# A change to a kernel

A Trainium2 kernel in raw Bass. Each change is traced through the code before it is run; then its result is given, and at the end why.

## The inputs

From the reference program:

~~~python
kernel_name = 'mk_seq_postln_d2_jaxref_r8_f2ff04'
~~~

The reference program's inputs, by name, type and shape:

~~~text
L0_attn_x: float32 [2, 1024, 128]
L0_attn_Wq: float32 [128, 128]
L0_attn_bq: float32 [128]
L0_attn_Wk: float32 [128, 128]
L0_attn_bk: float32 [128]
L0_attn_Wv: float32 [128, 1024]
L0_attn_bv: float32 [1024]
L0_attn_gamma: float32 [128]
L0_attn_beta: float32 [128]
L0_ffn_w1_w: float32 [512, 128]
L0_ffn_w1_s: float32 [512]
L0_ffn_w2_w: float32 [512, 128]
L0_ffn_w2_s: float32 [512]
L0_ffn_h1_w: float32 [512, 512]
L0_ffn_h1_s: float32 [512]
L0_ffn_h2_w: float32 [512, 512]
L0_ffn_h2_s: float32 [512]
L0_ffn_w3_w: float32 [128, 512]
L0_ffn_w3_s: float32 [128]
L1_attn_Wq: float32 [128, 128]
L1_attn_Wk: float32 [128, 128]
L1_attn_Wv: float32 [128, 128]
L1_attn_conv_q: float32 [128, 4]
L1_attn_conv_k: float32 [128, 4]
L1_attn_conv_v: float32 [128, 4]
L1_attn_Wb: float32 [128, 4]
L1_attn_fir_short: float32 [4, 32, 3]
L1_attn_fir_long: float32 [4, 32, 31]
L1_attn_Wg: float32 [128, 4]
L1_attn_bg: float32 [4]
L1_attn_Wl: float32 [128, 12]
L1_attn_bl: float32 [12]
L1_attn_log_temp: float32 [4]
L1_attn_rms_w: float32 [32]
L1_attn_Wo: float32 [128, 128]
L1_ffn_k0: bool [256, 512]
L1_ffn_k1: bool [512, 512]
L1_ffn_k2: bool [512, 128]
L1_ffn_s0: float32 []
L1_ffn_s1: float32 []
L1_ffn_s2: float32 []
~~~

## The kernel

This version passes the check below. Parts that the changes do not touch are left out, as marked.

~~~python
import concourse.bass as bass
from concourse import mybir
from contextlib import ExitStack
F32, F32R, BF16, U8 = mybir.dt.float32, mybir.dt.float32r, mybir.dt.bfloat16, mybir.dt.uint8
ALU = mybir.AluOpType
ACT = mybir.ActivationFunctionType
AX = mybir.AxisListType
P = 128
D = 128
B, S = 2, 1024
NT = B * S // P
GT = 512
GROUPS = B * S // GT
H0 = 8
NH = B * H0
# ... lines 16 to 20 left out
C = 32
CONV, FIRS, FIRL = 4, 3, 31
class Chain:
    def __init__(self, engine, semaphore, base=0):
        self.engine, self.semaphore, self.base, self.n = engine, semaphore, base, 0
# ... lines 26 to 35 left out
def build(nc, dr, out_dram):
    x_dram = dr["L0_attn_x"]
    q_scratch = nc.dram_tensor("q_scratch", (B, P, 3, S), F32, kind="Internal").ap()
    k_scratch = nc.dram_tensor("k_scratch", (B, P, 3, S), F32, kind="Internal").ap()
    with ExitStack() as ctx:
        program(nc, dr, out_dram, x_dram, q_scratch, k_scratch, ctx)
def program(nc, dr, out_dram, x_dram, q_scratch, k_scratch, ctx):
# ... lines 43 to 46 left out
    ps = ctx.enter_context(nc.psum_tensor("ps", [P, 8, 512], F32))
# ... lines 48 to 57 left out
    bc = prep[:].rearrange("p (b c n e) -> p b c n e", b=B, c=4, n=8)
# ... lines 59 to 61 left out
    head_ones, eye32 = sb("head_ones", [P, P]), sb("eye32", [P, C])
# ... lines 63 to 86 left out
    MAXB, RINGB, PVB = 0, 4, 7
# ... lines 88 to 95 left out
    qst, kst = sb("qst", [P, STACKS, S], F32R), sb("kst", [P, STACKS, S], F32R)
# ... lines 97 to 99 left out
    one, bv_all = sb("one", [1, P]), sb("bv_all", [P, P])
    vp = sb("vp", [P, NH, 8, 32])
    prob = sb("prob", [P, PROBS, S])
# ... lines 103 to 125 left out
    XCOLS = S + CONV - 1
# ... lines 127 to 138 left out
    inv_flat = sb4("inv_flat", [P, B, 3, C * C])
    tT0 = sb4("tT0", [P, 32, 2 * C])
    fir_diag = sb4("fir_diag", [P, TAPS, C])
    mt = tT0[:].rearrange("p a x -> p (a x)").rearrange("p (b c n e) -> p b c n e", b=B, c=4, n=8)
    state = sb4("state", [P, 33, B, C])
    filtered = sb4("filtered", [P, 2, 4, GT])
    ka = sb4("ka", [P, NT, 4, 2, C])
    vk = sb4("vk", [P, NT, 4, 2, C])
    low = sb4("low", [P, 4, NT, C])
    sb4("below_x4", [P, 2 * S])
    xf = sb4("xf", [P, GT])
    x_hi, x_lo = sb4("x_hi4", [P, B, XCOLS], F32R), sb4("x_lo4", [P, B, XCOLS], F32R)
    kq = sb4("kq", [P, 2, B * S])
    vpad = sb4("vpad", [P, B, S + FIRL - 1])
    ks, qs = kq[:, 0, :], kq[:, 1, :]
    rn = xn[:].rearrange("p a n d -> p a (n d)")
    lp, tp, prod = (inv_flat[:, :, i].rearrange("p b (i e) -> p b i e", i=C) for i in range(3))
    filtered_tok = filtered[:].rearrange("p k h (n g e) -> p k g n h e", n=4, g=4)
    blend = low[:].rearrange("p h (a n) e -> p (h a) (n e)", a=1)
    osq, oT = (vk[:, 8 * i:8 * i + 4].rearrange("p n h a e -> p (n h a e)").rearrange("p (i t) -> p i t", i=2) for i in range(2))
    mv3, st63, rs3 = mv, st6, rs
    u_blocks = low[:].rearrange("p h n e -> p (h n e)").rearrange("p (n h d e) -> p n h d e", n=8, h=4, d=2)
    low_dram = nc.dram_tensor("low_dram", (B, 4, 8, 4, C, C), F32, kind="Internal").ap()
    inv_dram = nc.dram_tensor("inv_dram", (B, 4, 8, 4, C, C), F32, kind="Internal").ap()
    def uw(b, r, n, h):
        o = (4 * n + h) * 64
        return inv_flat[r, b].rearrange("p i e -> p (i e)")[:, o:o + 64]
    def rows(ap, g):
        return ap[:, GT * g:GT * g + GT]
    def v_rows(g):
        return vpad[:, g // 2, FIRL - 1 + GT * (g % 2):FIRL - 1 + GT * (g % 2) + GT]
    def heads(ap):
        return ap.rearrange("p (n h e) -> p n h e", h=4, e=C)
    def per_head(ap):
        return ap.rearrange("p n (h o) -> p n h o", o=1).broadcast_to([P, ap.shape[1], 4, C])
    FINAL = (0, 2, 1, 3)
    sub.close()
    blocks = ExitStack()
    def sb_blocks(name, shape, dt=F32):
        return blocks.enter_context(nc.sbuf_tensor(name, shape, dt))
    sb_blocks("below_state", [P, LIVE + 6 * C * C + 2 * C * C + TAPS * C + C])
    tT1 = sb_blocks("tT1", [P, 32, 2 * C])
    sb_blocks("below_kd", [P, C + 4 * S + 4 * S + 4 * S + 2 * S + C])
    kd0 = sb_blocks("kd0", [P, 8, 4, 2, 2, C])
    kd1 = sb_blocks("kd1", [P, 8, 4, 2, 2, C])
    blocks.close()
    tT, kd = (tT0, tT1), (kd0, kd1)
    last_stage = ExitStack()
    def sb5(name, shape, dt=F32):
        return last_stage.enter_context(nc.sbuf_tensor(name, shape, dt))
    sb5("live", [P, LIVE])
    h_hi, h_lo = sb5("h_hi5", [P, 2, FB, GT], F32R), sb5("h_lo5", [P, 2, FB, GT], F32R)
    y_feat = sb5("y_feat5", [P, GT])
    mv4, st64, rs4 = sb5("mv4", [P, GROUPS, 4, 2]), sb5("st64", [P, GROUPS, 4, 6]), sb5("rs4", [P, GROUPS, 4])
    x_lo_flat, wc_flat = x_lo[:].rearrange("p b c -> p (b c)"), wc_parts[:].rearrange("p a i k c -> p (a i k c)")
# ... lines 194 to 200 stand in the diff
        def sem_first(name):
            first_sems.append(sem(name))
            return first_sems[-1]
        x_in = [sem_first(f"x_in{g}") for g in range(GROUPS)]
        ln_weights_in, qk_weights_in, wv_in = sem_first("ln_weights_in"), sem_first("qk_weights_in"), sem_first("wv_in")
        qk_bias_in = sem_first("qk_bias_in")
        bv_in, bv_summed, bv_psum, bv_spread = sem_first("bv_in"), sem_first("bv_summed"), sem_first("bv_psum"), sem_first("bv_spread")
        ident_ready, ones_set, ones_in = sem_first("ident_ready"), sem_first("ones_set"), sem_first("ones_in")
        x_stats_ready, x_rstd_ready, xn_ready = sem_first("stats_ready"), sem_first("rstd_ready"), sem_first("xn_ready")
        xnT_psum, xnT_ready, wv_summed = sem_first("xnT_psum"), sem_first("xnT_ready"), sem_first("wv_summed")
        q_psum, k_psum, v_psum = sem_first("q_psum"), sem_first("k_psum"), sem_first("v_psum")
        q_hi, k_hi, q_lo, k_lo, v_ready = sem_first("q_hi"), sem_first("k_hi"), sem_first("q_lo"), sem_first("k_lo"), sem_first("v_ready")
        first_rows_stored = sem_first("first_rows_stored")
        splits_stored = [sem_first(f"splits_stored{g}") for g in range(GROUPS)]
        stack_in = [sem_first(f"stack_in{p}") for p in range(STACKS)]
        max_psum, max_done = sem_first("max_psum"), sem_first("max_done")
        shift_split, shift_in = sem_first("shift_split"), [sem_first("shift_in0"), sem_first("shift_in1")]
        ring_psum, ring_done = sem_first("ring_psum"), sem_first("ring_done")
        pv_done, folded_ready, out_divided, out_added = sem_first("pv_done"), sem_first("folded_ready"), sem_first("out_divided"), sem_first("out_added")
        dve_step, pool_step = sem("dve_step"), sem("pool_step")
        masks_ready, cleared = sem("masks_ready"), sem("cleared")
        padded, temp_exp = sem("padded"), sem("temp_exp")
        T_BANK, V_BANK = (4, 5, 4, 4), 7
        Q_BANK, K_BANK = (0, 2, 5, 5), (1, 3, 6, 6)
        BV_BANK = 6
        EARLY = 2 * DK0
        def score_step(u, m):
            return 4 * (u + 1) + LAG + m
        def pv_step(u, m):
            return score_step(u, m) + PV_LAG + (u % 2 == 0 and m == 0)
        def shift_step(u):
            return 4 * (u + 1) + 2
        LAST = pv_step(UNITS - 1, 3)
        ring = {}
        for step in range(LAST + 1):
            for u in range(UNITS):
                if shift_step(u) == step:
                    ring["shift", u] = len(ring)
                for m in range(4):
                    if score_step(u, m) == step:
                        ring["score", u, 2 * m] = len(ring)
                        ring["score", u, 2 * m + 1] = len(ring)
        ring_order = sorted(ring, key=ring.get)
        def half_of(columns, half):
            return columns.rearrange("p (j a c) -> p a j c", a=2, c=P)[:, half]
        stats1_ready, rstd1_ready, x1_ready = sem("ln1_stats"), sem("ln1_rstd"), sem("x1_ready")
        stats2_ready, rstd2_ready, x2_ready = sem("ln2_stats"), sem("ln2_rstd"), sem("x2_ready")
        x1T_psum, x1T_hi, x1T_lo = sem("x1T_psum"), sem("x1T_hi"), sem("x1T_lo")
        gate_psum, up_psum = sem("gate_psum"), sem("up_psum")
        gate_silu, h_ready = sem("silu_done"), sem("h_ready")
        hid2_psum = sem("hid_psum")
        hi2_ready, lo2_ready = sem("h_hi_ready"), sem("h_lo_ready")
        y2_psum, y2_scaled, y2T_psum, y2_added = sem("y_psum"), sem("y_scaled"), sem("yT_psum"), sem("y_added")
        again = iter(first_sems)
# ... lines 255 to 271 left out
        tT_zeroed, state_zeroed, kd_zeroed, kd_in = sem4("tT_zeroed"), sem4("state_zeroed"), sem4("kd_zeroed", 2), sem4("kd_in", 2)
# ... lines 273 to 275 left out
        uw_psum, uw_ready, mg_psum, m_ready, g_ready, b_psum, b_ready = (
            sem4("uw_psum"), sem4("uw_ready"), sem4("mg_psum"), sem4("m_ready"), sem4("g_ready"), sem4("b_psum"), sem4("b_ready"))
# ... lines 278 to 293 left out
        def _(sp):
# ... lines 295 to 330 left out
            for r in (48, 112):
                sp.dma_start(kst[r:r + 2, :, :].bitcast(F32), ones_row.rearrange("p (o t) -> p o t", o=1).broadcast_to([2, STACKS, S])).then_inc(ones_in, 16)
# ... lines 333 to 339 left out
            def load_ffn_weights(i):
# ... lines 341 to 343 left out
                elif i < 11:
# ... lines 345 to 350 left out
            for h in range(NH):
# ... lines 352 to 366 left out
                if h == 7:
                    for i, n in enumerate(CONVS):
                        sp.dma_start(wqkv[:, i, :], dr[f"L1_attn_W{n}"]).then_inc(w4_in, 16)
                        sp.dma_start(tap_rows[:, i, :], dr[f"L1_attn_conv_{n}"].rearrange("(o c) k -> o (c k)", o=1).broadcast_to([P, P * CONV])).then_inc(w4_in, 16)
# ... lines 371 to 374 left out
                if h == 8:
# ... lines 376 to 378 left out
                    for dst, name, n in ((gate_bias[:, 0:4], "bg", 4), (gate_bias[:, 4:16], "bl", 12), (temp[:], "log_temp", 4)):
                        sp.dma_start(dst, dr["L1_attn_" + name].rearrange("(o n) -> o n", o=1).broadcast_to([P, n])).then_inc(w4_in, 16)
# ... lines 381 to 393 left out
            for i in range(3):
                sp.dma_start(s_in[:, i:i + 1], dr[f"L1_ffn_s{i}"].rearrange("(o n) -> o n", o=1).broadcast_to([P, 1])).then_inc(signs_in, 16)
            for b in range(B):
# ... lines 397 to 426 left out
        def place_u(engine_copy, eng, b, chunks):
            eng.wait_ge(uw_ready, 4 * b + 4)
# ... lines 429 to 436 left out
        def invert(engine, eng, link, b):
            eng.wait_ge(low_in[b], 16)
            for j in range(C - 1):
                n, m = j + 1, C - 1 - j
                part = prod[:, b, 0:n, 0:m]
                link(engine.tensor_tensor(part, lp[:, b, j + 1:C, j:j + 1].rearrange("p i o -> p o i").broadcast_to([P, n, m]),
                                          tp[:, b, 0:n, j:j + 1].broadcast_to([P, n, m]), ALU.mult))
# ... lines 444 to 451 left out
        def times_beta(engine, eng, g):
            for i, ready, done in ((0, vtok_ready, vb_ready), (1, ktok_ready, kb_ready)):
                eng.wait_ge(ready, g + 1)
                for n in range(4):
                    t = 4 * g + n
                    src = vtok[:, t, :].rearrange("p (h e) -> p h e", h=4) if i == 0 else ka[:, t, :, 0, :]
                    last = engine.tensor_tensor(vk[:, t, :, i, :], src,
                                                gates[:, t, 0:4].rearrange("p (h o) -> p h o", o=1).broadcast_to([P, 4, C]), ALU.mult)
                last.then_inc(done[g // 2], 1)
        def triangles_times_beta(engine, eng, g):
            eng.wait_ge(tri_masked, g + 1)
            t = 4 * g
            for h in range(4):
                tri = low[:, h, t:t + 4, :]
                last = engine.tensor_tensor(tri, tri, gates[:, t:t + 4, h:h + 1].broadcast_to([P, 4, C]), ALU.mult)
            last.then_inc(low_ready[g // 2], 1)
        @block.scalar
        def _(act):
# ... lines 470 to 587 left out
            for g in range(GROUPS):
                for i in range(3):
                    act.wait_ge(conv_psum, 3 * g + i + 1)
                    dst = (rows(ks, g), rows(qs, g), v_rows(g))[i]
# ... lines 592 to 606 left out
            def clear_keys(b):
                nc.scalar.copy(kd[b][:].rearrange("p n h a d e -> p (n h a d e)"), zero[:].broadcast_to([P, 32 * 4 * C])).then_inc(kd_zeroed[b], 1)
# ... lines 609 to 612 left out
            def copy_filtered(k):
                act.wait_ge(fir_psum, 2 - k)
                for h in range(4):
                    nc.scalar.copy(filtered[:, k, h, :], ps[:, FIR_BANK[k] + h, :]).then_inc(fir_copied, 1)
            def copy_filtered_tokens(k):
                for h in range(4):
                    act.wait_ge(fir_tok_psum, 4 * (1 - k) + h + 1)
                    nc.scalar.copy(filtered[:, k, h, :], ps[:, FIR_BANK[k] + h, :]).then_inc(fir_tok_ready, 1)
            def copy_uw(b):
                act.wait_ge(uw_psum, b + 1)
                for k in range(4):
                    nc.scalar.copy(inv_flat[:, b].rearrange("p i e -> p (i e)")[:, 512 * k:512 * k + 512],
                                   ps[:, UW_BANK[b] + k, :]).then_inc(uw_ready, 1)
            def copy_b(b):
                act.wait_ge(b_psum, b + 1)
                for c in range(4):
                    last = nc.scalar.copy(bc[:, b, c], ps[:, B_BANK[b] + c // 2, :].rearrange("p (n d e) -> p n d e", d=2, e=C)[:, :, c % 2, :])
# ... lines 630 to 710 left out
        def _(pool):
# ... lines 712 to 749 left out
            def finish_head(h):
                pool.wait_ge(folded_ready, 2 * h + 2)
                f = folded[:, h % 2]
                link(nc.gpsimd.tensor_tensor(att[:], f[:, :, 0:DK0], rsum[:].rearrange("p (m o) -> p m o", o=1).broadcast_to([P, 8, DK0]), ALU.mult))
# ... lines 754 to 777 left out
            def make_masks(h):
                q = slice(32 * h, 32 * h + 32)
                link(nc.gpsimd.memset(head_ones[q, q], 1.0))
                link(nc.gpsimd.tensor_copy(eye32[q, :], ident[q, q]))
# ... lines 782 to 805 left out
                    link(make_masks(0))
            for g in range(3):
                rstd2(g, stats1_ready, rstd1_ready, mv, rs)
            finish_head(NH - 2)
            finish_head(NH - 1)
            pool.wait_ge(out_added, NH)
            for h in range(1, 3):
                link(make_masks(h))
            make_masks(3).then_inc(masks_ready, 1)
            pool.wait_ge(masks_ready, 1)
            rstd2(3, stats1_ready, rstd1_ready, mv, rs)
            rstd2(0, stats2_ready, rstd2_ready, mv2, rs2)
            pool.wait_ge(cleared, 1)
            link(nc.gpsimd.memset(xf[:, 0:2 * (CONV - 1)], 0.0))
            for b in range(B):
                link(nc.gpsimd.tensor_copy(x_hi[:, b, 0:CONV - 1], xf[:, 0:CONV - 1]))
                link(nc.gpsimd.tensor_copy(x_lo[:, b, 0:CONV - 1], xf[:, 0:CONV - 1]))
            nc.gpsimd.memset(vpad[:, :, 0:FIRL - 1], 0.0).then_inc(padded, 1)
            for g in range(1, GROUPS):
                rstd2(g, stats2_ready, rstd2_ready, mv2, rs2)
            pool.wait_ge(y2T_psum, GROUPS)
            link(nc.gpsimd.memset(zero[:], 0.0))
            link(nc.gpsimd.memset(tT0[:], 0.0))
            nc.gpsimd.memset(tT1[:], 0.0).then_inc(tT_zeroed, 1)
            start_inverse(nc.gpsimd, link, 0)
            pool.wait_ge(rest_in, 16 * 7)
            eye = eye32[:].rearrange("p (o e) -> p o e", o=1)
            nc.gpsimd.tensor_tensor(fir_diag[:, 0:FIRL, :], eye.broadcast_to([P, FIRL, C]),
                                    fir_l[:].rearrange("p (t o) -> p t o", o=1).broadcast_to([P, FIRL, C]), ALU.mult)
            nc.gpsimd.tensor_tensor(fir_diag[:, FIRL:TAPS, :], eye.broadcast_to([P, FIRS, C]),
                                    fir_s[:].rearrange("p (t o) -> p t o", o=1).broadcast_to([P, FIRS, C]), ALU.mult).then_inc(diag_ready, 1)
            nc.gpsimd.tensor_scalar(wo1[:], wo1[:], rmsw[:, 0:1], None, ALU.mult).then_inc(wo_scaled, 1)
            for g in range(2):
                pool.wait_ge(beta_ready, g + 1)
                times_beta(nc.gpsimd, pool, g)
                triangles_times_beta(nc.gpsimd, pool, g)
            pool.wait_ge(signs_in, 16 * 6)
            link(nc.gpsimd.tensor_scalar(s_sign[:, 0:2], s_in[:, 0:2], 0.0, 2.0, ALU.is_ge, ALU.mult))
            link(nc.gpsimd.tensor_scalar(s_sign[:, 0:2], s_sign[:, 0:2], -1.0, None, ALU.add))
            link(nc.gpsimd.tensor_tensor(s_out[:, 0:2], s_in[:, 0:2], s_sign[:, 0:2], ALU.mult))
            link(nc.gpsimd.tensor_scalar(s_out[:, 2:3], s_in[:, 2:3], 8.0, None, ALU.mult))
            link(nc.gpsimd.tensor_tensor(s_out[:, 2:3], s_out[:, 2:3], s_out[:, 0:1], ALU.mult))
            link(nc.gpsimd.tensor_tensor(s_out[:, 2:3], s_out[:, 2:3], s_out[:, 1:2], ALU.mult))
            link(nc.gpsimd.tensor_scalar(s_twice[:], s_sign[:, 1:2], 2.0, None, ALU.mult))
            link(nc.gpsimd.memset(s_neg[:], -1.0))
            nc.gpsimd.tensor_tensor(s_neg[:, 0:1], s_neg[:, 1:2], s_sign[:, 1:2], ALU.mult).then_inc(scalars_ready, 1)
            invert(nc.gpsimd, pool, link, 0)
            for b in range(B):
                pool.wait_ge(low_stored[b], 64)
            nc.gpsimd.memset(low[:], 0.0).then_inc(low_zeroed, 1)
            pool.wait_ge(mix_done, 1)
            pool.wait_ge(g_ready, 1)
            for g in FINAL:
                last = nc.gpsimd.tensor_tensor(vtok[:, 4 * g:4 * g + 4, :].rearrange("p n (h e) -> p n h e", h=4),
# ... lines 860 to 870 stand in the diff
                nc.gpsimd.tensor_tensor(v4, v4, filtered_tok[:, 1, g], ALU.add).then_inc(local_ready, 1)
            def rstd(i, stats, mvt, rst, ready):
                g = FINAL[i]
                pool.wait_ge(stats, i + 1)
                link(nc.gpsimd.tensor_scalar(rst[:, g, :], mvt[:, g, :, 1], LN_EPS, None, ALU.add))
                nc.gpsimd.tensor_tensor(rst[:, g, :], rst[:, g, :], neg_half[:, 0:4], ALU.pow).then_inc(ready, 1)
            for i in range(3):
                rstd(i, stats_ready, mv3, rs3, rstd_ready)
            rstd(3, stats_ready, mv3, rs3, rstd_ready)
            for i in range(GROUPS):
                rstd(i, stats5_ready, mv4, rs4, rstd5_ready)
        @block.vector
        def _(dve):
            link = Chain(dve, dve_step)
            def row_stats(g, ready, st, mvt):
                if ready is stats1_ready:
                    dve.wait_ge(out_added, 4 * g + 4)
                for n in range(4):
                    last = nc.vector.bn_stats(st[:, g, n, :], X[:, 4 * g + n, :])
                link(last)
                for n in range(4):
                    last = nc.vector.bn_aggr(mvt[:, g, n, :], st[:, g, n, :])
                last.then_inc(ready, 1)
            def normalise_rows2(g, rstd, ready, mvt, rst):
                dve.wait_ge(rstd, g + 1)
                for n in range(4):
                    tile = X[:, 4 * g + n, :]
                    last = nc.vector.tensor_scalar(tile, tile, mvt[:, g, n, 0:1], rst[:, g, n:n + 1], ALU.subtract, ALU.mult)
                last.then_inc(ready, 1)
            def split_x1(g):
                dve.wait_ge(x1T_hi, g + 1)
                nc.vector.tensor_tensor(x1t_lo[:], ps[:, 1, :], x1t_hi[:].bitcast(F32), ALU.subtract).then_inc(x1T_lo, 1)
            def gate_up(g, o):
                dve.wait_ge(gate_silu, 4 * g + o + 1)
                dve.wait_ge(up_psum, 4 * g + o + 1)
                nc.vector.scalar_tensor_tensor(hf[:, o, :], ps[:, 4 + o, :], ffn_scale[:, 1, o:o + 1], hf[:, o, :],
                                               ALU.mult, ALU.mult).then_inc(h_ready, 1)
            def rest(g, layer, o):
                dve.wait_ge(hi2_ready, 12 * g + 4 * layer + o + 1)
                nc.vector.tensor_tensor(h2_lo[:, layer, o, :], hf[:, o, :], h2_hi[:, layer, o, :].bitcast(F32), ALU.subtract).then_inc(lo2_ready, 1)
            def add_y(g):
                dve.wait_ge(y2T_psum, g + 1)
                x4 = X[:, 4 * g:4 * g + 4, :].rearrange("p n d -> p (n d)")
                nc.vector.tensor_tensor(x4, x4, ps[:, 7, :], ALU.add).then_inc(y2_added, 1)
            def split_x(g):
                dve.wait_ge(xhi_ready, g + 1)
                cols = slice(CONV - 1 + GT * (g % 2), CONV - 1 + GT * (g % 2) + GT)
                nc.vector.tensor_tensor(x_lo[:, g // 2, cols], ps[:, 0, :], x_hi[:, g // 2, cols].bitcast(F32), ALU.subtract).then_inc(xlo_ready, 1)
            def square(g, i):
                dve.wait_ge(silu_done, 3 * g + i + 1)
                if g >= 1:
                    dve.wait_ge(ss_psum, 2 * g - 1 + i)
                t = rows((ks, qs)[i], g)
                nc.vector.tensor_tensor(sq[:, i, :], t, t, ALU.mult).then_inc(sq_ready, 1)
            def normalise(g, i):
                dve.wait_ge(rn_ready, 2 * g + i + 1)
                t = rows((ks, qs)[i], g)
                nc.vector.tensor_tensor(t, t, rn[:, i, :], ALU.mult).then_inc(normed, 1)
            def gate_logits(g):
# ... lines 930 to 934 left out
                nc.vector.tensor_tensor(gates[:, n4, 4:8], gp[:, :, 4:8], bias[:, :, 0:4].broadcast_to([P, 4, 4]), ALU.add)
                link(nc.vector.tensor_tensor(mixw[:, n4, :], gp[:, :, 8:20], bias[:, :, 4:16].broadcast_to([P, 4, 12]), ALU.add))
                for j in range(3):
                    last = nc.vector.tensor_tensor(mixw[:, n4, j:12:3], mixw[:, n4, j:12:3],
                                                   temp[:].rearrange("p (o h) -> p o h", o=1).broadcast_to([P, 4, 4]), ALU.mult)
# ... lines 940 to 943 left out
                nc.vector.tensor_tensor(logits, logits, gm.rearrange("p (a o) -> p a o", o=1).broadcast_to([P, 16, 3]),
# ... lines 945 to 950 left out
            def masks(g):
                dve.wait_ge(tri_psum, g + 1)
                n4 = slice(4 * g, 4 * g + 4)
                def mask4(m):
                    return m[:].rearrange("p (a o e) -> p a o e", a=1, o=1).broadcast_to([P, 4, 4, C])
# ... lines 956 to 990 left out
            def values(g):
                b, half = g // 2, g % 2
                dve.wait_ge(v_psum, g + 1)
                nc.vector.tensor_tensor(vp[:, 8 * b:8 * b + 8, 4 * half:4 * half + 4, 0:DK0],
                                        ps[:, V_BANK, :].rearrange("p (t h e) -> p h t e", t=4, e=DK0),
                                        bv_all[:].rearrange("p (h o e) -> p h o e", o=1, e=DK0).broadcast_to([P, 8, 4, DK0]), ALU.add).then_inc(v_ready, 1)
# ... lines 997 to 1008 left out
            def row_max(u, j):
# ... lines 1010 to 1013 left out
                pair = ps[:, MAXB + 2 * (s % 2):MAXB + 2 * (s % 2) + 2, :].rearrange("p c t -> p (c t)")
                nc.vector.tensor_reduce(nmx[:, u % 2, j:j + 1], pair, AX.X, ALU.max, negate=True).then_inc(max_done, 1)
# ... lines 1016 to 1072 left out
                if g >= 1:
                    normalise_rows2(g - 1, rstd2_ready, x2_ready, mv2, rs2)
                rest(g, 2, 0)
                if g + 1 < GROUPS:
                    split_x1(g + 1)
                else:
                    split_x(0)
                for o in range(1, FB):
                    rest(g, 2, o)
                if g + 1 < GROUPS:
                    gate_up(g + 1, 0)
                    gate_up(g + 1, 1)
            dve.wait_ge(temp_exp, 1)
            dve.wait_ge(w4_in, 16 * W4_LOADS)
            gate_logits(0)
            split_x(1)
            square(0, 0)
            add_y(GROUPS - 1)
            square(0, 1)
            dve.wait_ge(y2_added, GROUPS)
            row_stats(GROUPS - 1, stats2_ready, st62, mv2)
            gate_sigmoids(0)
            normalise(0, 0)
            normalise_rows2(GROUPS - 1, rstd2_ready, x2_ready, mv2, rs2)
            normalise(0, 1)
            start_inverse(nc.vector, link, 1)
            for g in range(1, GROUPS):
                gate_logits(g)
                if g + 1 < GROUPS:
                    split_x(g + 1)
                square(g, 0)
                square(g, 1)
                if g == 1:
                    dve.wait_ge(masks_ready, 1)
                masks(g - 1)
                if g >= 3:
                    triangles_times_beta(nc.vector, dve, g - 1)
                    times_beta(nc.vector, dve, g - 1)
                gate_sigmoids(g)
                normalise(g, 0)
                normalise(g, 1)
            masks(3)
            triangles_times_beta(nc.vector, dve, 3)
            times_beta(nc.vector, dve, 3)
            dve.wait_ge(gates_exp, GROUPS)
            logits = mixw[:].rearrange("p n (h j) -> p (n h) j", j=3)
            gs = gsum[:].rearrange("p n h -> p (n h)")
            nc.vector.tensor_scalar(keep_local[:], gates[:, :, 4:8], -1.0, 1.0, ALU.mult, ALU.add)
            link(nc.vector.tensor_reduce(gs, logits, AX.X, ALU.add))
            link(nc.vector.reciprocal(gs, gs))
            link(nc.vector.tensor_tensor(gs, gs, keep_local[:].rearrange("p n h -> p (n h)"), ALU.mult))
            nc.vector.tensor_tensor(logits, logits, gs.rearrange("p (a o) -> p a o", o=1).broadcast_to([P, 4 * NT, 3]),
                                    ALU.mult).then_inc(mix_done, 1)
            invert(nc.vector, dve, link, 1)
# ... lines 1127 to 1135 stand in the diff
                last.then_inc(m_ready, 1)
                for c in range(4):
                    q = qs[:, S * b:S * b + S].rearrange("p (n c t) -> p c n t", n=8, c=4)[:, c]
                    last = nc.vector.tensor_tensor(q, q, product(c, 1), ALU.subtract)
                last.then_inc(g_ready, 1)
            def weigh(i):
                g = FINAL[i]
                n4 = slice(4 * g, 4 * g + 4)
                for k in range(2):
                    part = filtered_tok[:, k, g]
                    last = nc.vector.tensor_tensor(part, part, per_head(mixw[:, n4, 2 - k:12:3]), ALU.mult)
                last.then_inc(weighted, 1)
            place_u(nc.vector.tensor_copy, dve, 0, (2, 3))
            transitions(0)
            dve.wait_ge(fir_tok_ready, 8)
            weigh(0)
            weigh(1)
            weigh(2)
            weigh(3)
            dve.wait_ge(signs_in, 16 * 6)
            nc.vector.tensor_tensor(sw0[:], k0[:, 0, :], k0[:, 1, :], ALU.subtract)
            place_u(nc.vector.tensor_copy, dve, 1, (2, 3))
            transitions(1)
            def blend_global(i):
                g = FINAL[i]
                dve.wait_ge(o_psum, i // 2 + 1)
                for a in range(2):
                    src = ps[:, 4 + 2 * (i // 2):6 + 2 * (i // 2), 256 * a + P * (i % 2):256 * a + P * (i % 2) + P]
                    last = nc.vector.tensor_tensor(heads(blend[:, g, :])[:, :, 2 * a:2 * a + 2, :], src.rearrange("p k (n e) -> p n k e", e=C),
                                                   per_head(gates[:, 4 * g:4 * g + 4, 4:8])[:, :, 2 * a:2 * a + 2, :], ALU.mult)
                last.then_inc(gated, 1)
            def blend_local(i):
                g = FINAL[i]
                dve.wait_ge(gated, i + 1)
                dve.wait_ge(local_ready, i + 1)
                nc.vector.tensor_tensor(blend[:, g, :], blend[:, g, :], vtok[:, 4 * g:4 * g + 4, :].rearrange("p n d -> p (n d)"), ALU.add).then_inc(blended, 1)
            def sum_squares(i):
                g = FINAL[i]
                dve.wait_ge(osq_ready, i + 1)
                nc.vector.tensor_reduce(oss[:, g, :], osq[:, i % 2, :].rearrange("p (a e) -> p a e", e=C), AX.X, ALU.add).then_inc(oss_ready, 1)
            def scale_o(i):
                g = FINAL[i]
                dve.wait_ge(ors_ready, i + 1)
                b3 = blend[:, g, :].rearrange("p (a e) -> p a e", e=C)
                nc.vector.tensor_tensor(b3, b3, ors[:, g, :].rearrange("p (a o) -> p a o", o=1).broadcast_to([P, 16, C]), ALU.mult).then_inc(o_scaled, 1)
            def add_y4(i):
                g = FINAL[i]
                dve.wait_ge(y_psum, i + 1)
                x4 = X[:, 4 * g:4 * g + 4, :].rearrange("p n d -> p (n d)")
                nc.vector.tensor_tensor(x4, x4, ps[:, Y4_BANK, :], ALU.add).then_inc(y4_added, 1)
            def statistics(i, added, st, mvt, ready):
                g = FINAL[i]
                dve.wait_ge(added, i + 1)
                for n in range(4):
                    last = nc.vector.bn_stats(st[:, g, n, :], X[:, 4 * g + n, :])
                link(last)
                for n in range(4):
                    last = nc.vector.bn_aggr(mvt[:, g, n, :], st[:, g, n, :])
                last.then_inc(ready, 1)
            def normalise_rows(i, rstd, mvt, rst, ready):
# ... lines 1196 to 1222 left out
            dve.wait_ge(b_ready, B)
            for j in range(STEPS):
                added = bc[:, :, j % 4, j // 4, :]
                if j == 0:
                    nc.vector.tensor_copy(state[:, 1], added).then_inc(state_ready, 1)
                else:
                    dve.wait_ge(state_psum, j)
                    nc.vector.tensor_tensor(state[:, j + 1], ps[:, j % 2, 0:B * C].rearrange("p (b e) -> p b e", b=B), added,
# ... lines 1231 to 1292 left out
        def _(pe):
# ... lines 1294 to 1466 left out
            def row_scores(u, j):
# ... lines 1468 to 1475 left out
                nc.tensor.matmul(ps[:, bank + 1, :], qst[64:112, p, P * k:P * k + P], kst[64:112, p, GT:S],
# ... lines 1477 to 1588 left out
                    triangles(g - 1)
                conv(g, 2)
                if g >= 1:
                    k_to_tokens(g - 1)
                sums(g, 1)
            v_to_tokens(GROUPS - 1)
            triangles(GROUPS - 1)
            k_to_tokens(GROUPS - 1)
            def filter_values(k, taps):
                for t in taps:
                    for i in range(16):
                        h, g = i % 4, (i + i // 4) % 4
                        f = slice(32 * h, 32 * h + 32)
                        off = GT * (g % 2) + (0, FIRL - FIRS)[k] + t
                        last = nc.tensor.matmul(ps[32 * g:32 * g + 32, FIR_BANK[k] + h, :], fir_diag[f, (0, FIRL)[k] + t, :], vpad[f, g // 2, off:off + GT],
                                                start=(t == 0), stop=(t == (FIRL, FIRS)[k] - 1), skip_group_check=True)
                return last
            def filtered_to_tokens(k):
                for h in range(4):
                    pe.wait_ge(fir_copied, 4 * (1 - k) + h + 1)
                    for n in range(4):
                        last = nc.tensor.transpose(ps[:, FIR_BANK[k] + h, P * n:P * n + P], filtered[:, k, h, P * n:P * n + P], ident[:])
                    last.then_inc(fir_tok_psum, 1)
            pe.wait_ge(diag_ready, 1)
            pe.wait_ge(att_ready, GROUPS)
            filter_values(1, range(FIRS)).then_inc(fir_psum, 1)
            pe.wait_ge(ktok_ready, GROUPS)
            pe.wait_ge(ln_done, 2 * GROUPS)
            pe.wait_ge(gates_biased, GROUPS)
            filter_values(0, range(8))
            filtered_to_tokens(1)
            filter_values(0, range(8, FIRL)).then_inc(fir_psum, 1)
            def pair(p):
                return slice(64 * p, 64 * p + 64)
            def times_inverse(b):
                pe.wait_ge(inv_in[b], 4 * 16)
                pe.wait_ge(vb_ready[b], 2)
                pe.wait_ge(kb_ready[b], 2)
                for n in range(8):
                    for h in range(4):
                        for p in range(2):
                            r = pair(p)
                            last = nc.tensor.matmul(ps[r, UW_BANK[b] + n // 2, (4 * (n % 2) + h) * 64:(4 * (n % 2) + h) * 64 + 64], tT[b][r, 8 * h + n, :],
                                                    vk[r, 8 * b + n, h].rearrange("p a e -> p (a e)"), start=True, stop=True)
                last.then_inc(uw_psum, 1)
            def inputs_of_state(b):
                pe.wait_ge(u_placed, 2 * b + 2)
                for n in range(8):
                    for p in range(2):
                        r = pair(p)
                        for h in range(4):
                            last = nc.tensor.matmul(ps[32 * h:32 * h + 32, B_BANK[b] + p, 2 * C * n:2 * C * n + 2 * C],
                                                    ka[r, 8 * b + n, h, 0, :], u_blocks[r, n, h].rearrange("p d e -> p (d e)"), start=True, stop=True)
                last.then_inc(b_psum, 1)
            def transition_products(b):
                pe.wait_ge(kd_in[b], 4 * 16)
                for n in range(8):
                    pe.wait_ge(uw_ready, 4 * b + n // 2 + 1)
# ... lines 1647 to 1653 stand in the diff
                o = 256 * (h // 2) + P * b + C * (n % 4)
                return 4 + 2 * (n // 4) + h % 2, slice(o, o + C)
            def begin_outputs(b, n, pairs_of_heads=(0, 1)):
                for h in range(2 * pairs_of_heads[0], 2 * pairs_of_heads[-1] + 2):
                    bank, cols = o_place(b, n, h)
                    for p in range(2):
                        r = pair(p)
                        last = nc.tensor.matmul(ps[r, bank, cols], kd[b][r, n, h, 1].rearrange("p d e -> p (d e)"), uw(b, r, n, h)[:, 0:32],
                                                start=(b == 0 and n % 4 == 0 and h < 2), stop=False, skip_group_check=True)
                return last
            pe.wait_ge(fir_tok_ready, 4)
            def keep_busy(bank, n):
                for _ in range(n):
                    nc.tensor.matmul(ps[:, bank, :], sw1[:, 0, 0:P], sw1[:, 1, :], start=True, stop=True)
            pe.wait_ge(signs_ready, 1)
            keep_busy(7, 4)
            filtered_to_tokens(0)
            times_inverse(0)
            pe.wait_ge(fir_tok_ready, 8)
# ... lines 1673 to 1687 stand in the diff
                begin_outputs(0, n)
            pe.wait_ge(state_zeroed, 1)
            def o_region(b, n, c, h):
                bank, cols = o_place(b, n, h)
                return ps[32 * c:32 * c + 32, bank, cols]
            def outputs(n, i):
                for b in range(B):
                    for h in range(4):
                        f, c = slice(32 * h, 32 * h + 32), (h + i) % 4
                        last = nc.tensor.matmul(o_region(b, n, c, h), qs[f, chunk(8 * b + n, c)], state[f, 4 * n + c, b, :], start=False,
                                                stop=True, skip_group_check=True)
                return last
            pe.wait_ge(g_ready, B)
            pe.wait_ge(m_ready, B)
            pe.wait_ge(b_ready, B)
            def o_to_features(i, tiles):
                g = FINAL[i]
                pe.wait_ge(o_scaled, i + 1)
                if i >= 1:
                    pe.wait_ge(oT_ready, i)
                for n in tiles:
                    last = nc.tensor.transpose(ps[:, OT_BANK, P * n:P * n + P], blend[:, g, P * n:P * n + P], ident[:])
                if tiles[-1] == 3:
                    last.then_inc(oT_psum, 1)
            def project(i, tiles):
                pe.wait_ge(oT_ready, i + 1)
                if i >= 1:
                    pe.wait_ge(y4_added, i)
                for n in tiles:
                    last = nc.tensor.matmul(ps[:, Y4_BANK, P * n:P * n + P], oT[:, i % 2, P * n:P * n + P], wo1[:], start=True, stop=True)
                if tiles[-1] == 3:
                    last.then_inc(y_psum, 1)
            pe.wait_ge(wo_scaled, 1)
            for j in range(1, STEPS):
                n, c = j // 4, j % 4
                pe.wait_ge(state_ready, j)
                for b in range(B):
                    for h in range(4):
                        f = slice(32 * h, 32 * h + 32)
                        last = nc.tensor.matmul(ps[f, j % 2, C * b:C * b + C], mt[f, b, c, n, :], state[f, j, b, :], start=True, stop=True)
                last.then_inc(state_psum, 1)
                if j == 4:
                    pe.wait_ge(o_begun, 1)
                if j == 20:
                    pe.wait_ge(o_begun, 2)
                if n >= 1:
                    last = outputs(n - 1, c)
# ... lines 1735 to 1743 stand in the diff
                if j == 19:
                    last.then_inc(o_psum, 1)
                if j == 30:
                    last.then_inc(o_piece, 1)
                if j == 26:
                    o_to_features(0, (0, 1))
                if j == 27:
                    o_to_features(0, (2, 3))
                if j == 28:
                    project(0, (0, 1))
                if j == 29:
                    project(0, (2, 3))
            pe.wait_ge(state_ready, STEPS)
            outputs(6, 3).then_inc(o_piece, 1)
            for i in range(4):
                pe.wait_ge(o_piece, i + 1)
                outputs(7, i).then_inc(o_psum if i == 3 else o_piece, 1)
            o_to_features(1, (0, 1, 2, 3))
            keep_busy(0, 3)
            def x3_transposes(i):
                g = FINAL[i]
                pe.wait_ge(x3_ready, i + 1)
                if i == 0:
                    pe.wait_ge(oT_ready, 2)
                for n in range(4):
                    last = nc.tensor.transpose(ps[:, X3T_BANK[i], P * n:P * n + P], X[:, 4 * g + n, :], ident[:])
                last.then_inc(x3T_psum, 1)
            def first(i):
                pe.wait_ge(x3T_hi, i + 1)
                pe.wait_ge(x3T_lo, i + 1)
                for o in range(FB):
                    if o == Y4_BANK and i < 3:
                        pe.wait_ge(y4_added, i + 2)
                    w = sw0[:, P * o:P * o + P]
                    nc.tensor.matmul(ps[:, o, :], w, xt_lo, start=True, stop=False)
                    nc.tensor.matmul(ps[:, o, :], w, xt_hi, start=False, stop=True).then_inc(hid_psum[0], 1)
            def hidden(i, o):
                if o == 2 and i == 0:
                    pe.wait_ge(gated, GROUPS)
                if o == 2 and i >= 1:
                    pe.wait_ge(y5_added, i)
                for k in range(FB):
                    if o == 0:
                        pe.wait_ge(lo_ready, 8 * i + k + 1)
                    w = sw1[:, k, P * o:P * o + P]
                    nc.tensor.matmul(ps[:, 4 + o, :], w, h_lo[:, 0, k, :], start=(k == 0), stop=False)
                    last = nc.tensor.matmul(ps[:, 4 + o, :], w, h_hi[:, 0, k, :], start=False, stop=(k == FB - 1))
                last.then_inc(hid_psum[1], 1)
            def y_to_tokens(i):
                pe.wait_ge(y5_scaled, i + 1)
                for n in range(4):
                    last = nc.tensor.transpose(ps[:, 6, P * n:P * n + P], y_feat[:, P * n:P * n + P], ident[:])
                last.then_inc(y5T_psum, 1)
            project(1, (0, 1, 2, 3))
            keep_busy(0, 4)
            x3_transposes(0)
            keep_busy(0, 6)
# ... lines 1801 to 1828 left out
def kernel(**inputs):
# ... lines 1830 to 1834 left out
    for name, a in inputs.items():
# ... lines 1836 to 1838 left out
        elif name.startswith("L0_ffn") and name.endswith("_w"):
            a = a.T
        elif name.startswith("L0_ffn") and name.endswith("_s") and a.size > 128:
            a = a.reshape(-1, 128).T
        elif a.ndim == 0:
# ... lines 1844 to 1847 left out
    out = nc.dram_tensor("out", (B * S, D), _mybir.dt.float32, kind="ExternalOutput").ap()
    build(nc, dr, out)
    r = _run(nc, [arrays], core_ids=[0])
    return r.results[0]["out"].reshape(B, S, D)
~~~

## The check

Each version is built for the chip and then run in the instruction-level simulator with its race detector on. The run must end, and the outputs must be finite and agree with the reference within bounds. A version can fail by a data race, a semaphore race, a deadlock, NaN or inf, wrong values, a read of memory that it has not written, or a refusal by the build. The simulator fills memory that was never written with NaN and refuses most reads of bytes that still belong to an earlier tile.

## Change 1, to the kernel above

~~~diff
--- before.py
+++ after.py
@@ -194,7 +194,7 @@
     sw1 = wc_flat[:, 0:FB * FH].rearrange("p (k n) -> p k n", k=FB)
     sw2 = wc_flat[:, FB * FH:FB * FH + FB * D].rearrange("p (k n) -> p k n", k=FB)
     xt_hi, xt_lo = x_lo_flat[:, GT:2 * GT], x_lo_flat[:, 2 * GT:3 * GT]
-    FIR_BANK, UW_BANK, MG_BANK, B_BANK = (0, 4), (4, 0), (0, 4), (4, 0)
+    FIR_BANK, UW_BANK, MG_BANK, B_BANK = (0, 4), (4, 0), (0, 0), (4, 4)
     OT_BANK, Y4_BANK, X3T_BANK = 2, 3, (2, 1, 1, 1)
     with nc.Block() as block:
         first_sems = []
@@ -860,11 +860,10 @@
                                                vtok[:, 4 * g:4 * g + 4, :].rearrange("p n (h e) -> p n h e", h=4),
                                                per_head(mixw[:, 4 * g:4 * g + 4, 0:12:3]), ALU.mult)
             link(last)
+            pool.wait_ge(uw_psum, B)
+            nc.gpsimd.memset(state[:, 0], 0.0).then_inc(state_zeroed, 1)
+            pool.wait_ge(g_ready, 2)
             for i, g in enumerate(FINAL):
-                if i == 2:
-                    pool.wait_ge(uw_psum, B)
-                    nc.gpsimd.memset(state[:, 0], 0.0).then_inc(state_zeroed, 1)
-                    pool.wait_ge(g_ready, 2)
                 v4 = vtok[:, 4 * g:4 * g + 4, :].rearrange("p n (h e) -> p n h e", e=C)
                 pool.wait_ge(weighted, i + 1)
                 link(nc.gpsimd.tensor_tensor(v4, v4, filtered_tok[:, 0, g], ALU.add))
@@ -1127,9 +1126,9 @@
             def transitions(b):
                 dve.wait_ge(mg_psum, b + 1)
                 def product(c, a):
-                    pair = ps[:, MG_BANK[b] + 2 * (c // 2):MG_BANK[b] + 2 * (c // 2) + 2, :].rearrange("p k (n x) -> p (k n) x", x=4 * C)
-                    o = 2 * C * a + C * (c % 2)
-                    return pair[:, :, o:o + C]
+                    both = ps[:, MG_BANK[b]:MG_BANK[b] + 4, :].rearrange("p k (n x) -> p (k n) x", x=8 * C)
+                    o = 4 * C * (c // 2) + 2 * C * a + C * (c % 2)
+                    return both[:, :, o:o + C]
                 for c in range(4):
                     last = nc.vector.tensor_tensor(mt[:, b, c], eye32[:].rearrange("p (o e) -> p o e", o=1).broadcast_to([P, 8, C]),
                                                    product(c, 0), ALU.subtract)
@@ -1647,7 +1646,7 @@
                     for p in range(2):
                         r = pair(p)
                         for h in range(4):
-                            last = nc.tensor.matmul(ps[32 * h:32 * h + 32, MG_BANK[b] + 2 * p + n // 4, 4 * C * (n % 4):4 * C * (n % 4) + 4 * C],
+                            last = nc.tensor.matmul(ps[32 * h:32 * h + 32, MG_BANK[b] + n // 2, 4 * C * (2 * (n % 2) + p):4 * C * (2 * (n % 2) + p) + 4 * C],
                                                     uw(b, r, n, h)[:, 32:64], kd[b][r, n, h].rearrange("p a d e -> p (a d e)"), start=True, stop=True)
                 last.then_inc(mg_psum, 1)
             def o_place(b, n, h):
@@ -1673,15 +1672,16 @@
             transition_products(0)
             keep_busy(7, 5)
             inputs_of_state(0)
-            keep_busy(7, 8)
+            keep_busy(7, 3)
             pe.wait_ge(m_ready, 1)
             pe.wait_ge(g_ready, 1)
+            for n in range(4, 8):
+                begin_outputs(0, n)
             times_inverse(1)
             pe.wait_ge(b_ready, 1)
             transition_products(1)
-            keep_busy(3, 5)
+            keep_busy(5, 6)
             inputs_of_state(1)
-            keep_busy(3, 2)
             pe.wait_ge(m_ready, 2)
             pe.wait_ge(g_ready, 2)
             for n in range(4):
@@ -1735,9 +1735,9 @@
                 if 1 <= j < 4:
                     for t in ((0, 1), (2,), (3,))[j - 1]:
                         begun = begin_outputs(1, t)
-                if 4 <= j < 20:
-                    begun = begin_outputs(c // 2, 3 + n, (c % 2,))
-                if j < 28:
+                if 4 <= j < 20 and c % 2 == 1:
+                    begun = begin_outputs(1, 3 + n, (c // 2,))
+                elif 4 <= j < 28:
                     keep_busy(3, 1)
                 if j == 3 or j == 19:
                     begun.then_inc(o_begun, 1)
~~~

### Trace

1. The hunks in order.
 - Hunk 1: `MG_BANK` goes from (0, 4) to (0, 0), and `B_BANK` from (4, 0) to (4, 4). `FIR_BANK` and `UW_BANK` stay at (0, 4) and (4, 0).
 - Hunk 2 (pool): the wait on `uw_psum`, the memset of `state[:, 0]` with `state_zeroed`, and the wait `g_ready` >= 2 move from i == 2 to before the `FINAL` loop.
 - Hunk 3 (dve): `product` reads four banks from `MG_BANK[b]` in blocks of 8*C.
 - Hunk 4 (pe): `transition_products` writes bank `MG_BANK[b] + n // 2`, with p inside the columns.
 - Hunk 5 (pe): `begin_outputs(0, 4..7)` is issued before `times_inverse(1)`. Fillers become `keep_busy(7, 3)` and `keep_busy(5, 6)`, and `keep_busy(3, 2)` goes.
 - Hunk 6 (pe): in the step loop, batch 1 alone begins at odd c. `keep_busy(3, 1)` runs at the other steps from 4 to 27.

2. Do the new write and read layouts of the transition products agree (hunks 3 and 4)? For n = 0, p = 0 the write is bank 0, columns 0 to 127. For n = 3, p = 1 it is bank 1, columns 128*(2+1) = 384 to 511. For n = 7, p = 1 it is bank 3, 384 to 511. The read flattens (k n) with x = 256, giving entry n at bank n // 2, column 256*(n % 2), plus `o = 4 * C * (c // 2) + 2 * C * a + C * (c % 2)`. For c = 3, a = 1, n = 3 that is bank 1, 256 + 128 + 64 + 32 = 480, which is the last 32 columns of the p = 1 block. The inner order a, d, e matches `kd[b][r, n, h].rearrange("p a d e -> p (a d e)")`. Each output is 128 columns inside one bank, and the read has 8 by 32 elements, as `mt[:, b, c]` needs. The layouts agree.

3. Does `transition_products(1)` overwrite u/w results not yet copied? `times_inverse(1)` fills banks 0 to 3 (`UW_BANK[1]` = 0), chunk n // 2 in bank n // 2. ACT's `copy_uw(1)` increments `uw_ready` once per bank k. PE does `pe.wait_ge(uw_ready, 4 * b + n // 2 + 1)`: for n = 0 value 5, bank 0 copied; for n = 3 value 6, bank 1 copied; for n = 7 value 8, bank 3 copied. Each write goes to exactly the bank that its wait covers. ACT may read bank 1 while PE writes bank 0, which are different banks. Closed by that wait.

4. Are banks 0 to 3 free for `times_inverse(1)`? DVE reads products of batch 0 there. `m_ready` >= 1 and `g_ready` >= 1 stand before it, and `g_ready` comes after the last `product(c, 1)` read. For `transition_products(0)` the earlier content is the filtered tokens, covered by `pe.wait_ge(fir_tok_ready, 8)`. Closed.

5. Banks 4 to 7 with batch 0. `times_inverse(0)` fills 4 to 7. `transition_products(0)` waits up to `uw_ready` 4, so all four are copied. `inputs_of_state(0)` then writes 4 and 5, and the fillers write 7. Moved `begin_outputs(0, n)` for n = 4..7: `o_place` gives bank 4 + 2*1 + h % 2, that is 6 or 7. Its operands are `kd[0]`, waited for in `transition_products(0)`, and `uw(0, ...)`, copied. At n = 4, h = 0 and h = 1, start is true, which clears bits in 6 and 7 for their quadrants. Later begins in these banks have start false on disjoint columns and find clear bits, so they overwrite. No filler writes bank 6 or 7 afterwards: the next ones name 5 and 3. Closed.

6. `keep_busy(5, 6)` follows `pe.wait_ge(b_ready, 1)`, so `copy_b(0)` has read banks 4 and 5. The increment line of `copy_b` is left out, but it belongs to the last of four in-order ACT copies. `inputs_of_state(1)` then overwrites bank 5 with start=True. Fine.

7. What guards banks 4 and 5 after `inputs_of_state(1)`? It writes `ps[..., B_BANK[b] + p, ...]` = banks 4 and 5 now, all 512 columns (2*32*8), and increments `b_psum` to 2. ACT's `copy_b(1)` waits for `b_psum` >= 2 and reads `ps[:, B_BANK[b] + c // 2, :]`, banks 4 and 5, in four copies. On PE the next instructions are `pe.wait_ge(m_ready, 2)`, `pe.wait_ge(g_ready, 2)`, then `for n in range(4): begin_outputs(0, n)`. For n = 0 `o_place(0, 0, 0)` gives 4 + 0 + 0 = 4, columns 0 to 31; h = 1 gives bank 5. So PE writes banks 4 and 5 at n = 0..3. The wait `pe.wait_ge(b_ready, B)` stands only after those matmuls.

8. Could `m_ready` or `g_ready` reaching 2 imply that `copy_b(1)` ended? Both are incremented by DVE in `transitions(1)`, which waits for `mg_psum` >= 2. PE raised `mg_psum` to 2 in `transition_products(1)`, before `keep_busy(5, 6)` and `inputs_of_state(1)`. Before it, DVE ran `place_u(..., 1, (2, 3))`, which waits for `uw_ready`. Nothing in `transitions(1)` waits for `b_psum`, `b_ready` or any ACT work after `b_psum` = 2; the second `b_psum` increment itself can come after `g_ready` = 2. So an arbitrarily slow ACT leaves the reads outstanding. In the old numbering `B_BANK[1]` was 0, so the copy read banks 0 and 1, while the begins in 4 and 5 needed only DVE's reads of `MG_BANK[1]` = 4. The bank swap removed the reason those waits sufficed.

9. Is the overlap also likely in time? `transitions(1)` has 8 DVE operations of 256 elements and starts before the six fillers and the 64 input matmuls, so `g_ready` can be met near the time PE reaches it. ACT's four copies begin only after the last input matmul. PE would then write bank 4 while ACT reads it. The Trainium skill's PSUM page says TensorE write against ScalarE read on one bank and quadrant is a collision, unarbitrated. Start=True does not protect the data either: columns 0 to 31 of bank 4 are overwritten.

10. Pool hunk: is there a cycle? `uw_psum` = 2 needs `times_inverse(1)`, which needs `m_ready` and `g_ready` at 1, `inv_in[1]`, `vb_ready[1]`, `kb_ready[1]`. None needs `local_ready`. `g_ready` = 2 needs `mg_psum` = 2 and DVE's `weigh` calls, which wait for `fir_tok_ready`. PE waits for `state_zeroed` after the memset's inputs exist. `local_ready` is used only by `blend_local`, later. No cycle. The `state[:, 0]` memset still follows the `uw_psum` wait covering reads of `tT`.

11. Loop hunk: at j = 5 and 7 batch 1, n = 4, gets head pairs 0 and 1; at j = 17 and 19, n = 7. At j = 19 `begun` is fresh and `o_begun` rises to 2. `outputs(4, 0)` first touches n = 4 at j = 20, after `pe.wait_ge(o_begun, 2)`. Bank 3 filler starts at j = 4, ends at 27, and `project(0, ...)` writes bank 3 at 28. Sound.

12. Weighing: layouts, the u/w bank reuse, pool order and step loop hold. The one fault is the unordered pair of ACT `copy_b(1)` reads of banks 4 and 5 and PE `begin_outputs(0, 0..3)` writes to them. No wait orders it on any schedule, and it is met before any output is compared. The forecast is that the race detector reports this PSUM conflict.

Verdict before the run: it fails with a data race (chance of passing: 4 in 100).

### Result

The version failed with a data race.

~~~text
PsumBankConflict: PSUM bank conflict (core 0): PE WRITE(ps) and the earlier PE WRITE(ps) both use PSUM bank 0, partitions 0-31, and nothing orders them: the earlier instruction is PE instruction #3316 and engine PE is only synchronized with PE instructions through #3315. PSUM collision: two Tensor Engine matmuls from different row tiles (stationary operands at SBUF partitions 0 and 64, tiling mode 64x32) write the same PSUM bank quadrant (partitions 0-31 and 0-31) without ordering. The PE array runs different row tiles of one tiling mode concurrently; on trn2 this is NRT error 1004 (PSUM_COLLISION) at 4 or more fp32 columns per matmul and silently wrong sums at 1-2 columns.
Prior Instruction I-8023 :  PE Matmult wait:S[uw_ready0]>=1 out=[dt.float32@ps_set:[[4096, 32], [1, 128]]] in=[dt.float32@kd0_set:[[4096, 64], [1, 128]], dt.float32@inv_flat_set+32:[[6144, 64], [1, 32]]] start_tensor_calc=True stop_tensor_calc=True tile_size=(64, 32) tile_position=(0, 0) 
Current Instruction I-8027 :  PE Matmult out=[dt.float32@ps_set+128:[[4096, 32], [1, 128]]] in=[dt.float32@kd0_set+262144:[[4096, 64], [1, 128]], dt.float32@inv_flat_set+393248:[[6144, 64], [1, 32]]] start_tensor_calc=True stop_tensor_calc=True tile_size=(64, 32) tile_position=(64, 0) 
~~~

## Trying a fix

The message pairs two PE writes of bank 0, partitions 0-31. The prior one, at offset 0, takes `kd0` from partition 0; the current one, at offset 128, starts at 262144 = 64 * 4096, partition 64. They are p = 0 and p = 1 of `transition_products(0)`, n = 0, h = 0. The change's bank `MG_BANK[b] + n // 2` drops p, so both row tiles meet in every quadrant. The repair tried here gives each p its own banks, yet writes only banks already copied. Bank `2 * p + n // 4` with p outermost does both: p = 0 needs bank n // 4, at most n // 2; p = 1 follows the wait for all four. `product` must follow. Step 8's conflict, `begin_outputs(0, 0..3)` against `copy_b(1)`, also needs `b_ready` at 2.

~~~diff
--- before.py
+++ after.py
@@ -1127,7 +1127,7 @@
                 dve.wait_ge(mg_psum, b + 1)
                 def product(c, a):
-                    both = ps[:, MG_BANK[b]:MG_BANK[b] + 4, :].rearrange("p k (n x) -> p (k n) x", x=8 * C)
-                    o = 4 * C * (c // 2) + 2 * C * a + C * (c % 2)
-                    return both[:, :, o:o + C]
+                    pair = ps[:, MG_BANK[b] + 2 * (c // 2):MG_BANK[b] + 2 * (c // 2) + 2, :].rearrange("p k (n x) -> p (k n) x", x=4 * C)
+                    o = 2 * C * a + C * (c % 2)
+                    return pair[:, :, o:o + C]
                 for c in range(4):
                     last = nc.vector.tensor_tensor(mt[:, b, c], eye32[:].rearrange("p (o e) -> p o e", o=1).broadcast_to([P, 8, C]),
@@ -1642,10 +1642,10 @@
             def transition_products(b):
                 pe.wait_ge(kd_in[b], 4 * 16)
-                for n in range(8):
-                    pe.wait_ge(uw_ready, 4 * b + n // 2 + 1)
-                    for p in range(2):
-                        r = pair(p)
+                for p in range(2):
+                    r = pair(p)
+                    for n in range(8):
+                        pe.wait_ge(uw_ready, 4 * b + n // 2 + 1)
                         for h in range(4):
-                            last = nc.tensor.matmul(ps[32 * h:32 * h + 32, MG_BANK[b] + n // 2, 4 * C * (2 * (n % 2) + p):4 * C * (2 * (n % 2) + p) + 4 * C],
+                            last = nc.tensor.matmul(ps[32 * h:32 * h + 32, MG_BANK[b] + 2 * p + n // 4, 4 * C * (n % 4):4 * C * (n % 4) + 4 * C],
                                                     uw(b, r, n, h)[:, 32:64], kd[b][r, n, h].rearrange("p a d e -> p (a d e)"), start=True, stop=True)
                 last.then_inc(mg_psum, 1)
@@ -1683,4 +1683,5 @@
             keep_busy(5, 6)
             inputs_of_state(1)
+            pe.wait_ge(b_ready, 2)
             pe.wait_ge(m_ready, 2)
             pe.wait_ge(g_ready, 2)
~~~

Banks 0 and 1 now take only row tile 0, banks 2 and 3 only row tile 64, in both batches, and `uw_ready` covers every bank before its write. The earlier `b_ready` wait closes the ACT conflict without a cycle, since PE signals nothing between it and the later wait for B. The main risk is a further conflict in left-out ACT code, or an ordering on Pool that the first fault hid. Chance of passing: 80 in 100.

The patched version passed the check.

The pass bears out the row-tile cause in the simulator, but the patched version was not run on a chip. The patch cures it, giving up the layout of hunks 3 and 4 and p = 1's start before the fourth copy. The `b_ready` wait, not run alone, rests on `copy_b`'s left-out increment and ends the overlap of `copy_b(1)` with `begin_outputs(0, 0..3)`. What the try says of banks 0 to 3 holds only in part: of the transition products alone is it true that each bank takes one row tile, since `times_inverse(1)` writes banks 0 to 3 from both, in different quadrants; and in batch 0 the wait that frees these banks is the one on `fir_tok_ready`, not `uw_ready`.

## Why change 1 failed

The rule comes from the message and the Trainium skill's PSUM page: different row tiles may not write one bank and quadrant concurrently. Disjoint columns and PE issue order do not help. Before the change, `MG_BANK[b] + 2 * p + n // 4` gave each row tile its own two banks. A chip would be harmed: the page measured the collision error at 4 or more fp32 columns, and these writes have 128.

The trace in hindsight. The forecast of a data race was right, but it rested on another cause than the reported one: steps 7 to 9 decided it with ACT's `copy_b(1)` against `begin_outputs(0, 0..3)`, while the message names two PE matmuls of `transition_products(0)`, which come earlier.

Step 12 is false where it says "The one fault is the unordered pair"; the two row tiles in one bank are another, and the one reported. Its "the race detector reports this PSUM conflict" fails likewise, and so does its claim that the layouts hold. Step 2 computed banks and columns correctly but tested no row tile.

The conflict of steps 7 to 9 stands in the printed failing code, though no run reported it. The patched version lacks it, since `pe.wait_ge(b_ready, 2)` now precedes the begins in banks 4 and 5.

To carry over. When a change moves matmul outputs between PSUM banks, list for each bank and 32-partition quadrant the stationary start partitions of the small matmuls writing there; two different row tiles of one tiling mode in one such list need another bank, another quadrant, or a real wait or an explicit drain between them, even with disjoint columns.
